# A change to a kernel

A Trainium2 kernel in raw Bass. Each change is traced through the code before it is run; then its result is given, and at the end why.

## The inputs

From the reference program:

~~~python
kernel_name = 'mk_decoder_postln_d1_seqx_r8_e80d7c'
~~~

The reference program's inputs, by name, type and shape:

~~~text
x: float32 [8, 256, 128]
ctx_1024: float32 [8, 256, 128]
L0_attn_ln_scale: float32 [128]
L0_attn_ln_bias: float32 [128]
L0_attn_qkv_kernel: float32 [128, 3, 1024]
L0_attn_out_kernel: float32 [1024, 128]
L0_xattn_Wq: float32 [128, 128]
L0_xattn_Wk: float32 [128, 128]
L0_xattn_Wv: float32 [128, 128]
L0_xattn_gru_wih: float32 [384, 128]
L0_xattn_gru_whh: float32 [384, 128]
L0_xattn_gru_bih: float32 [384]
L0_xattn_gru_bhh: float32 [384]
L0_xattn_slot_norm_w: float32 [128]
L0_xattn_input_norm_w: float32 [128]
L0_ffn_w_g: float32 [128, 8]
L0_ffn_c_fc: float32 [8, 128, 512]
L0_ffn_c_proj: float32 [8, 512, 128]
~~~

## The kernel

This version passes the check below. Parts that the changes do not touch are left out, as marked.

~~~python
from contextlib import ExitStack
import concourse.bass as bass
from concourse import mybir
F32 = mybir.dt.float32
BF16 = mybir.dt.bfloat16
I32 = mybir.dt.int32
U32 = mybir.dt.uint32
ALU = mybir.AluOpType
ACT = mybir.ActivationFunctionType
AX = mybir.AxisListType
P = 128
B8 = 8
S, B, D = 8, 256, 128
N = S * B
T = N // P
H, DH = 16, 64
HP = H // 2
SG = 4
GL = T // SG
QB = 32
ITERS = 3
E, TOPK, F = 8, 2, 512
CAP = int(TOPK * 1.25 * N / E)
CAP += CAP % 2
CT = CAP // P
NT = E * CT
FC = F // P
NOWHERE = 1 << 20
OFF = -1.0e30
NEG_INF = -1.0e9
LN_EPS, RMS_EPS, SUM_EPS, OUT_EPS = 1e-6, 1e-6, 1e-6, 1e-5
def build(nc, x, ctx_in, ln_scale, ln_bias, qkv_w, out_w, Wq, Wk, Wv, wih, whh, bih, bhh,
          slot_w, input_w, w_g, c_fc, c_proj, out):
    with ExitStack() as ctx:
        def sb(name, shape, dt=F32):
            return ctx.enter_context(nc.sbuf_tensor(name, shape, dt))
        def sem(name):
            return ctx.enter_context(nc.semaphore(name))
        ps = ctx.enter_context(nc.psum_tensor("ps", [P, 8, 512], F32))
        xg = sb("xg", [P, T, D])
        ctx_t = sb("ctx_t", [P, T, D])
        wqkv = sb("wqkv", [P, 3 * H * DH])
        wo = sb("wo", [P, HP, D])
        x1T = sb("x1T", [P, N])
        x1n = sb("x1n", [P, T, D])
        h = wqkv[:, 0:N].rearrange("p (t d) -> p t d", t=T)
        kq = sb("kq", [P, N])
        vp = sb("vp", [P, T, D])
        ident = sb("ident", [P, P])
        full_mask = sb("full_mask", [P, P])
        mask = sb("mask", [P, QB])
        ones_b = sb("ones_b", [P, P], BF16)
        not_before = sb("not_before", [P, P], BF16)
        zeros = sb("zeros", [P, 8 * D])
        lnv = sb("lnv", [P, 8])
        st = sb("st", [P, T, 6])
        mv = sb("mv", [P, T, 2])
        var = sb("var", [P, T])
        rs = sb("rs", [P, T])
        rt = sb("rt", [P, T])
        xn = sb("xn", [P, GL, D])
        lnT = sb("lnT", [P, GL * P])
        pool_a = sb("pool_a", [P, HP * 512])
        pool_k = sb("pool_k", [P, HP * GL * 2 * P])
        pool_v = sb("pool_v", [P, GL * H * DH])
        pool_p = sb("pool_p", [P, 2 * H * P])
        qT = pool_a[:, :].rearrange("p (h n) -> p h n", h=HP)
        kz = pool_k[:, :].rearrange("p (h g z n) -> p h g z n", h=HP, g=GL, z=2)
        v = pool_v[:, :].rearrange("p (g n) -> p g n", g=GL)
        pbd = pool_p[:, :].rearrange("p (r h n) -> p r h n", r=2, h=H)
# ... lines 71 to 99 left out
        at = [0]
        def carve(pool, n):
            at[0] += n
            assert at[0] <= pool.shape[1], at[0]
            return pool[:, at[0] - n:at[0]]
        e_m = carve(pool_k, 1024).rearrange("p (r m k) -> p r m k", r=2, m=2)
        vr = carve(pool_k, 4 * (D + 1)).rearrange("p (r m d) -> p r m d", r=2, m=2)
        upd = carve(pool_k, 512).rearrange("p (r t d) -> p r t d", r=2, t=2)
        updT = carve(pool_k, 512).rearrange("p (r n) -> p r n", r=2)
        trz = carve(pool_k, 1024).rearrange("p (r t d) -> p r t d", r=2, t=2)
        new = carve(pool_k, 512).rearrange("p (r t d) -> p r t d", r=2, t=2)
        sn = carve(pool_k, 512).rearrange("p (r t d) -> p r t d", r=2, t=2)
        tmp = carve(pool_k, 256).rearrange("p (t d) -> p t d", t=2)
        tmp2 = carve(pool_k, 256).rearrange("p (t d) -> p t d", t=2)
        sq_out = carve(pool_k, 8 * D)
        n_mx = sb("n_mx", [P, 2, 2])
        den = sb("den", [P, 2, 2])
        r_sum = sb("r_sum", [P, 2])
        x2 = pool_v[:, 0:T * D].rearrange("p (t c) -> p t c", t=T)
        QN = TOPK * T
        hot_lo = pool_p[:, 0:QN * P // 2].bitcast(BF16).rearrange("p (q l) -> p q l", l=P)
        rows_hi = pool_a[:, 0:QN * NT].bitcast(BF16).rearrange("p (q l) -> p q l", l=2 * NT)
        wts_hi = pool_a[:, QN * NT:QN * NT * 5 // 2].bitcast(BF16).rearrange("p (q l) -> p q l", l=3 * NT)
        at[0] = 0
        xe = carve(pool_k, 2 * CAP).rearrange("p (r j c) -> p r j c", r=2, j=CT)
        xeT = carve(pool_k, 2 * CAP).rearrange("p (r n) -> p r n", r=2)
        hT = carve(pool_k, 2 * FC * CAP).rearrange("p (r f n) -> p r f n", r=2, f=FC)
        eo = pool_a[:, 0:2 * CAP].rearrange("p (r j d) -> p r j d", r=2, j=CT)
        tile_hot = pool_v[:, T * D:T * D + QN * NT // 2].bitcast(BF16).rearrange("p (q l) -> p q l", l=NT)
        part = [xg, ctx_t]
        row_i = sb("row_i", [P, TOPK * T + 1], I32)
        row_f = sb("row_f", [P, TOPK * T + 1])
        iota_pi = sb("iota_pi", [P, P], I32)
        iota_p = sb("iota_p", [P, P])
        slot_hi = sb("slot_hi", [P, TOPK * T], I32)
        slot_lo = sb("slot_lo", [P, TOPK * T], I32)
        hi_f = sb("hi_f", [P, TOPK * T])
        lo_f = sb("lo_f", [P, TOPK * T])
        wt = sb("wt", [P, TOPK * T])
        t_row = sb("t_row", [P, NT])
        t_wt = sb("t_wt", [P, NT])
        t_tmp = sb("t_tmp", [P, NT])
        w_cut = sb("w_cut", [P, 3, TOPK * T], BF16)
        t_dst = sb("t_dst", [P, NT], I32)
        t_src = sb("t_src", [P, NT], I32)
        iota_i = sb("iota_i", [P, E], I32)
        iota_e = sb("iota_e", [P, E])
# ... lines 147 to 162 left out
        x2_rows = nc.dram_tensor("x2_rows", [N, D], F32, kind="Internal").ap()
        results = nc.dram_tensor("results", [TOPK * N, D], F32, kind="Internal").ap()
# ... lines 165 to 180 left out
        cT_full, cT_free, kq_full, kq_free, v_full, v_free = (sem(n) for n in ("cT_full", "cT_free", "kq_full", "kq_free", "v_full", "v_free"))
        x1_ready, x1T_full, x1T_free, h0_full, h0_free, x1n_ready = (sem(n) for n in (
            "x1_ready", "x1T_full", "x1T_free", "h0_full", "h0_free", "x1n_ready"))
        (sn_ready, t12_full, snh_ready, sB_full, negmax, exB, vr_ready, u_full, upd_ready, t3_full, updT_ready,
         g_full, rz_ready, npre_ready, new_ready, h_ready) = (sem(n) for n in (
             "sn_ready", "t12_full", "snh_ready", "sB_full", "negmax", "exB", "vr_ready", "u_full", "upd_ready",
             "t3_full", "updT_ready", "g_full", "rz_ready", "npre_ready", "new_ready", "h_ready"))
        r_zeroed, x2_stored, rows_a, rows_b, wts_ready, rows_full, wts_full, wts_kept, dst_ready, src_ready = (sem(n) for n in (
            "r_zeroed", "x2_stored", "rows_a", "rows_b", "wts_ready", "rows_full", "wts_full", "wts_kept", "dst_ready", "src_ready"))
        sum_ready, x2_scale, x2_low, x2_high, lg_kept = (sem(n) for n in ("sum_ready", "x2_scale", "x2_low", "x2_high", "lg_kept"))
        halves_added, y_sums = sem("halves_added"), sem("y_sums")
        lo_ready, hi_ready = sem("lo_ready"), sem("hi_ready")
        x2T_full, x2T_free, lg_full = (sem(n) for n in ("x2T_full", "x2T_free", "lg_full"))
        hot_ready, rank_full, top_ready, expt_ready = (sem(n) for n in (
            "hot_ready", "rank_full", "top_ready", "expt_ready"))
        ld_xe0, ld_xe1, ld_we0, ld_we1 = (sem(n) for n in ("ld_xe0", "ld_xe1", "ld_we0", "ld_we1"))
        ld_xe, ld_we = [ld_xe0, ld_xe1], [ld_we0, ld_we1]
        xeT_full, xeT_free, fc_full, gelu_done, pr_full, eo_ready, returned0, returned1 = (sem(n) for n in (
            "xeT_full", "xeT_free", "fc_full", "gelu_done", "pr_full", "eo_ready", "returned0", "returned1"))
        returned = [returned0, returned1]
        ld_part = [sem(f"ld_part{q}") for q in range(4)]
        y_ready, y_act = sem("y_ready"), sem("y_act")
        stored = sem("stored")
        block = ctx.enter_context(nc.Block())
        B0_ITEMS = 1 + HP + GL
        B1_ITEMS = HP + GL
        def b0_item(sg, k):
            return B0_ITEMS * sg + k
        def b1_item(sg, k):
            return B1_ITEMS * sg + k
        def wait(eng, s, value):
            if not (isinstance(value, int) and value <= 0):
                eng.wait_ge(s, value)
        def quarter(tiles, j):
            return tiles[:, 8 * (j % 2) + j // 2:8 * (j % 2) + j // 2 + 7:2, :]
        BLOCKS = ITERS * B8
        @block.sync
        def _(sp):
            def load_tokens(g0, g1, loaded):
                for g in range(g0, g1):
                    sp.dma_start(xg[:, g, :], x[:, g * 16:(g + 1) * 16, :].rearrange("s l c -> l s c")
                                 ).then_inc(loaded, 16)
            load_tokens(0, GL, ld_x)
            sp.dma_start(wqkv[:, :], qkv_w.rearrange("c t k -> c (t k)")).then_inc(ld_w, 16)
            load_tokens(GL, T, ld_x_rest)
            sp.dma_start(wo[:, :, :], out_w.rearrange("(h k) c -> k h c", k=P)).then_inc(ld_wo, 16)
            sp.dma_start(ctx_t[:, :, :], ctx_in.rearrange("s (t p) c -> p (s t) c", p=P)).then_inc(ld_ctx, 16)
            for k, w in enumerate((Wq, Wk, Wv)):
                sp.dma_start(w_nat[:, k, :], w).then_inc(ld_small, 16)
            sp.dma_start(w_nat[:, 3:6, :], wih.rearrange("(g p) c -> p g c", p=P)).then_inc(ld_small, 16)
            sp.dma_start(w_nat[:, 6:9, :], whh.rearrange("(g p) c -> p g c", p=P)).then_inc(ld_small, 16)
            for k in range(3):
                sp.dma_start(b_rows[k:k + 1, 0, :], bih.rearrange("(a n) -> a n", a=1)).then_inc(ld_bias, 16)
                sp.dma_start(b_rows[k:k + 1, 1, :], bhh.rearrange("(a n) -> a n", a=1)).then_inc(ld_bias, 16)
            sp.dma_start(wg[:, :], w_g).then_inc(ld_bias, 16)
            sp.wait_ge(zeroed, 4)
            for a in range(TOPK * N // (P * 8)):
                sp.dma_start(results[a * P * 8:(a + 1) * P * 8, :].rearrange("(p j) c -> p j c", j=8),
                             zeros[:, :].rearrange("p (j c) -> p j c", j=8)).then_inc(r_zeroed, 16)
            def load_weights(e, r, reuse):
                if reuse:
                    sp.wait_ge(pr_full, e - 1)
                sp.dma_start(cfc[:, r, :], c_fc[e]).then_inc(ld_we[r], 16)
                sp.dma_start(cpr[:, r, :, :], c_proj[e].rearrange("(f p) d -> p f d", p=P)).then_inc(ld_we[r], 16)
            load_weights(0, 0, False)
            load_weights(1, 1, False)
            for half in range(2):
                sp.wait_ge(x2_high if half else x2_low, 2)
                sp.dma_start(x2_rows[half * N // 2:(half + 1) * N // 2, :].rearrange("(t p) c -> p t c", p=P),
                             x2[:, half * T // 2:(half + 1) * T // 2, :]).then_inc(x2_stored, 16)
            for e in range(2, E):
                load_weights(e, e % 2, True)
            for r in range(2):
                sp.wait_ge(returned[r], 16 * NT // 2)
            for q in range(4):
                for k in range(TOPK):
                    sp.dma_start(part[k][:, 4 * q:4 * q + 4, :],
                                 results[k * N + q * 512:k * N + (q + 1) * 512, :].rearrange("(t p) c -> p t c", p=P)
                                 ).then_inc(ld_part[q], 16)
            out_t = out.rearrange("s (t p) c -> p (s t) c", p=P)
            for q in range(4):
                sp.wait_ge(y_act if q < 2 else y_ready, q % 2 + 1)
                sp.dma_start(out_t[:, 4 * q:4 * q + 4, :], h[:, 4 * q:4 * q + 4, :]).then_inc(stored, 16)
            sp.wait_ge(stored, 64)
        @block.gpsimd
        def _(pool):
            pool.memset(ident[:, :], 0.0).then_inc(consts, 1)
            pool.memset(full_mask[:, :], 0.0).then_inc(consts, 1)
            pool.wait_ge(consts, 2)
            pool.affine_select(out=ident[:, :], in_=ident[:, :], compare_op=ALU.not_equal, fill=1.0,
                               base=0, pattern=[[-1, P]], channel_multiplier=1).then_inc(consts, 1)
            pool.affine_select(out=full_mask[:, :], in_=full_mask[:, :], compare_op=ALU.is_ge, fill=OFF,
# ... lines 273 to 292 left out
            def link(count, ins):
                ins.then_inc(pool_link, 1)
                pool.wait_ge(pool_link, count)
# ... lines 296 to 300 left out
            pool.wait_ge(consts, 15)
            link(5, pool.tensor_scalar(b_part[:, :], b_cut[:, :], ident[0:3, 0:1], None, ALU.mult))
            for k in (1, 2):
                link(4 * k + 2, pool.tensor_tensor(b_sum[:, :], b_sum[:, :], b_cut[:, :], ALU.subtract))
                link(4 * k + 3, pool.tensor_copy(b_cut[:, :], b_sum[:, :]))
                link(4 * k + 4, pool.tensor_scalar(b_one[:, :], b_cut[:, :], ident[0:3, k:k + 1], None, ALU.mult))
                link(4 * k + 5, pool.tensor_tensor(b_part[:, :], b_part[:, :], b_one[:, :], ALU.add))
            pool.tensor_copy(bias[0:3, :], b_part[:, :]).then_inc(biases, 1)
# ... lines 309 to 313 left out
            for j in range(4):
                pool.wait_ge(h0_free, j + 1)
                pool.tensor_copy(quarter(x1n, j), quarter(h, j)).then_inc(x1n_ready, 1)
            def second_sum(b):
                pool.wait_ge(h_ready, BLOCKS - B8 + b + (2 if b < 2 else 1))
                hb = h[:, 2 * b:2 * b + 2, :]
                pool.tensor_tensor(hb, hb, x1n[:, 2 * b:2 * b + 2, :], ALU.add).then_inc(sum_ready, 1)
            for b in range(5):
                second_sum(b)
            pool.wait_ge(x2_scale, 1)
            for t in range(T // 2):
                last = pool.tensor_scalar(x2[:, t, :], h[:, t, :], mv[:, t, 0:1], rs[:, t:t + 1], ALU.subtract, ALU.mult)
                if t % 4 == 3:
                    last.then_inc(x2_low, 1)
                if t == 1:
                    second_sum(5)
                if t == 5:
                    second_sum(6)
            pool.wait_ge(hi_ready, 1)
            pool.tensor_tensor(rows_hi[:, :, 0:NT], tile_hot, row_f[:, 0:QN].unsqueeze(2).to_broadcast([P, QN, NT]),
                               ALU.mult).then_inc(rows_a, 1)
            def fetch(e, r):
                if e >= 2:
                    pool.wait_ge(xeT_full, e - 1)
                for j in range(CT):
                    c = e * CT + j
                    pool.indirect_dma_start(xe[:, r, j, :], None, x2_rows[:, :],
                                            bass.IndirectOffsetOnAxis(t_src[:, c:c + 1], 0),
                                            bounds_check=N - 1, oob_is_err=False).then_inc(ld_xe[r], 16)
            def send_back(e, r):
                pool.wait_ge(eo_ready, e + 1)
                for j in range(CT):
                    c = e * CT + j
                    pool.indirect_dma_start(results[:, :], bass.IndirectOffsetOnAxis(t_dst[:, c:c + 1], 0),
                                            eo[:, r, j, :], None, bounds_check=TOPK * N - 1, oob_is_err=False
                                            ).then_inc(returned[r], 16)
            pool.wait_ge(x2_stored, 32)
            pool.wait_ge(src_ready, 1)
            fetch(0, 0)
            fetch(1, 1)
            pool.wait_ge(r_zeroed, 16 * TOPK * N // (P * 8))
            pool.wait_ge(dst_ready, 1)
            for e in range(E):
                if e + 2 < E:
                    fetch(e + 2, e % 2)
                send_back(e, e % 2)
            for q in range(4):
                pool.wait_ge(ld_part[q], 32)
                pool.tensor_tensor(xg[:, 4 * q:4 * q + 4, :], xg[:, 4 * q:4 * q + 4, :], ctx_t[:, 4 * q:4 * q + 4, :], ALU.add
                                   ).then_inc(halves_added, 1)
        @block.tensor
        def _(pe):
            def turn_tokens(sg):
                pe.wait_ge(xn_ready, sg + 1)
                wait(pe, b0_free, b0_item(sg, 0))
                for g in range(GL):
                    last = pe.transpose(ps[:, 0, g * P:(g + 1) * P], xn[:, g, :], ident[:, :])
                last.then_inc(b0_full, 1)
            def project(sg):
                for hp in range(HP):
                    pe.wait_ge(b0_free, b0_item(sg, 1 + hp))
                    pe.matmul(ps[:, 0, :], wqkv[:, hp * P:(hp + 1) * P], lnT[:, :], start=True, stop=True
                              ).then_inc(b0_full, 1)
                    wait(pe, b1_free_dve, b1_item(sg, hp))
                    wait(pe, b1_free_act, HP * sg + hp)
                    pe.matmul(ps[:, 1, :], wqkv[:, (HP + hp) * P:(HP + hp + 1) * P], lnT[:, :],
                              start=True, stop=True).then_inc(b1_full, 1)
            def values(sg):
                for g in range(GL):
                    pe.wait_ge(b0_free, b0_item(sg, 1 + HP + g))
                    pe.matmul(ps[:, 0, :], lnT[:, g * P:(g + 1) * P], wqkv[:, 2 * H * DH:2 * H * DH + 512],
                              start=True, stop=True).then_inc(b0_full, 1)
                    pe.wait_ge(b1_free_dve, b1_item(sg, HP + g))
                    if g == 0:
                        pe.wait_ge(b1_free_act, HP * sg + HP)
                    pe.matmul(ps[:, 1, :], lnT[:, g * P:(g + 1) * P], wqkv[:, 2 * H * DH + 512:3 * H * DH],
                              start=True, stop=True).then_inc(b1_full, 1)
            def scores(sg, first, g):
# ... lines 392 to 396 left out
                for half in range(2):
                    if not (first and g == 0):
                        pe.wait_ge(s_free1 if half else s_free0, n)
                    for k in range(4):
                        hp = 4 * half + k
                        last = pe.matmul(ps[:, 2 + 2 * half + k // 2, (k % 2) * 256:(k % 2) * 256 + 256],
                                         qT[:, hp, g * P:(g + 1) * P],
                                         kz[:, hp, g, :, :].rearrange("p z n -> p (z n)"), start=True, stop=True)
                    last.then_inc(s_full1 if half else s_full0, 1)
            def weigh(sg, g, first):
                n = GL * sg + g
# ... lines 408 to 410 left out
                for half in range(2):
                    if not (first and g == 0):
                        pe.wait_ge(ctx1 if half else ctx0, n)
                        if half == 1:
                            pe.wait_ge(o_free, n)
                    for hd in range(8 * half, 8 * half + 8):
                        lo = (hd % 2) * DH
                        last = pe.matmul(ps[lo:lo + DH, 6 + half, (hd // 2 % 4) * P:(hd // 2 % 4 + 1) * P],
                                         v[:, g, hd * DH:(hd + 1) * DH], pbd[:, g % 2, hd, :],
                                         start=True, stop=True)
                    last.then_inc(pv1 if half else pv0, 1)
            def output(n):
                pe.wait_ge(ld_wo, 16)
                pe.wait_ge(ctx0, n + 1)
                pe.wait_ge(ctx1, n + 1)
                for hp in range(HP):
                    last = pe.matmul(ps[:, 7, 0:P], ctxT[:, hp, :], wo[:, hp, :], start=(hp == 0), stop=(hp == HP - 1))
                last.then_inc(o_full, 1)
            def supergroup(sg, first, final):
                project(sg)
                if not first:
                    weigh(sg - 1, 2, False)
                scores(sg, first, 0)
                if not first:
                    output(GL * sg - 2)
                    weigh(sg - 1, 3, False)
                scores(sg, first, 1)
                if not first:
                    output(GL * sg - 1)
                values(sg)
                weigh(sg, 0, first)
                scores(sg, first, 2)
                if final:
                    turn_weights()
                else:
# ... lines 446 to 450 left out
            def turn_weights():
                pe.wait_ge(ld_small, 16 * 5)
                pe.wait_ge(b0_free, b0_item(SG, 0))
                pe.matmul(ps[:, 0, 0:P], w_nat[:, 1, :], w_nat[:, 0, :], start=True, stop=True)
                for k in range(2, 5):
                    last = pe.transpose(ps[:, 0, (k - 1) * P:k * P], w_nat[:, k, :], ident[:, :])
                last.then_inc(turned_w, 1)
                pe.wait_ge(b1_free_dve, b1_item(SG, 0))
                for k in range(5, 9):
                    last = pe.transpose(ps[:, 1, (k - 5) * P:(k - 4) * P], w_nat[:, k, :], ident[:, :])
                last.then_inc(turned_w, 1)
            def turn_context(q):
                pe.wait_ge(c_scaled, q + 1)
                if q < 2:
                    pe.wait_ge(w_done_dve, 3)
                    pe.wait_ge(w_done_act, 3)
                else:
                    pe.wait_ge(cT_free, q - 1)
                for k in range(4):
                    last = pe.transpose(ps[:, q % 2, k * P:(k + 1) * P], ctx_t[:, 4 * q + k, :], ident[:, :])
                last.then_inc(cT_full, 1)
            def turn_x1(q):
                pe.wait_ge(x1_ready, q + 1)
                if q < 2:
                    pe.wait_ge(cT_free, q + 3)
                else:
                    pe.wait_ge(x1T_free, q - 1)
                for k in range(4):
                    last = pe.transpose(ps[:, q % 2, k * P:(k + 1) * P], xg[:, 4 * q + k, :], ident[:, :])
                last.then_inc(x1T_full, 1)
# ... lines 481 to 494 left out
            for q in range(4):
                pe.wait_ge(s_free1 if q >= 2 else s_free0, T)
                pe.wait_ge(w_done_dve, 3)
                pe.wait_ge(cT_free, q + 1)
# ... lines 499 to 524 left out
            def turn_slots(n, b):
                pe.wait_ge(sn_ready, n + 1)
                wait(pe, snh_ready, n)
                for t in range(2):
                    pe.transpose(ps[:, 0, t * P:(t + 1) * P], sn[:, b % 2, t, :], ident[:, :])
                for t in range(2):
                    last = pe.transpose(ps[:, 0, (2 + t) * P:(3 + t) * P], h[:, 2 * b + t, :], ident[:, :])
                last.then_inc(t12_full, 1)
            def score_slots(n, b):
                pe.wait_ge(snh_ready, n + 1)
                wait(pe, exB, n)
                for m in range(2):
                    last = pe.matmul(ps[:, 1, m * 256:(m + 1) * 256], kq[:, (2 * b + m) * P:(2 * b + m + 1) * P],
                                     snh[:, b % 4, 0:256], start=True, stop=True)
                last.then_inc(sB_full, 1)
            def update_slots(n, b):
                pe.wait_ge(vr_ready, n + 1)
                pe.wait_ge(exB, n + 1)
                wait(pe, upd_ready, n)
                for t in range(2):
                    for m in range(2):
                        last = pe.matmul(ps[:, 2, t * 256:t * 256 + D + 1], e_m[:, b % 2, m, t * P:(t + 1) * P],
                                         vr[:, b % 2, m, :], start=(m == 0), stop=(m == 1))
                last.then_inc(u_full, 1)
            def turn_updates(n, b):
                pe.wait_ge(upd_ready, n + 1)
                wait(pe, updT_ready, n)
                for t in range(2):
                    last = pe.transpose(ps[:, 3, t * P:(t + 1) * P], upd[:, b % 2, t, :], ident[:, :])
                last.then_inc(t3_full, 1)
            def gates(n, b):
                pe.wait_ge(updT_ready, n + 1)
                wait(pe, npre_ready, n - 1)
                for t in range(2):
                    bank = ps[:, 4 + 2 * (b % 2) + t, :]
                    pe.matmul(bank, ones_b[:, :], bias[:, :], start=True, stop=False)
                    pe.matmul(bank[:, 0:3 * D], updT[:, b % 2, t * P:(t + 1) * P], w_ih[:, :], start=False, stop=False)
                    last = pe.matmul(bank[:, D:4 * D], snh[:, b % 4, 256 + t * P:256 + (t + 1) * P], w_hh[:, :],
                                     start=False, stop=True)
                last.then_inc(g_full, 1)
            def step(n, k):
                if 0 <= k < BLOCKS:
                    turn_updates(n, k % 8)
                if 0 <= k + 3 < BLOCKS:
                    turn_slots(n + 3, (k + 3) % 8)
                if 0 <= k + 2 < BLOCKS:
                    score_slots(n + 2, (k + 2) % 8)
                if 0 <= k + 1 < BLOCKS:
                    update_slots(n + 1, (k + 1) % 8)
                if 0 <= k < BLOCKS:
                    gates(n, k % 8)
            pe.wait_ge(biases, 1)
            pe.wait_ge(h0_free, 4)
            for k in range(-3, 3):
                step(k, k)
            with pe.Fori(0, ITERS - 1) as it:
                for k in range(3, 11):
                    step(8 * it + k, k)
            for k in range(8 * (ITERS - 1) + 3, BLOCKS):
                step(k, k)
            def turn_x2(q):
                pe.wait_ge(x2_high if q >= 2 else x2_low, q % 2 + 1)
                for k in range(4):
                    last = pe.transpose(ps[:, q, k * P:(k + 1) * P], x2[:, 4 * q + k, :], ident[:, :])
                last.then_inc(x2T_full, 1)
            def logits(t0, t1, bank):
                pe.wait_ge(x2T_free, t1 // 4)
                for t in range(t0, t1):
                    last = pe.matmul(ps[:, bank, t * E:(t + 1) * E], x1T[:, t * P:(t + 1) * P], wg[:, :],
                                     start=True, stop=True)
                last.then_inc(lg_full, 1)
# ... lines 596 to 605 left out
            pe.matmul(ps[:, 7, 0:256], not_before[:, :], hot_flat, start=True, stop=True).then_inc(rank_full, 1)
            pe.wait_ge(rows_a, 1)
            pe.wait_ge(rows_b, 1)
            for k in range(TOPK):
                pe.wait_ge(lo_ready, k + 1)
                for q in range(k * T, (k + 1) * T):
                    last = pe.matmul(ps[:, 4, 0:2 * NT], hot_lo[:, q, :], rows_hi[:, q, :], start=(q == 0),
                                     stop=(q == QN - 1))
            last.then_inc(rows_full, 1)
            def weights_table():
                pe.wait_ge(wts_ready, 1)
                for q in range(QN):
                    last = pe.matmul(ps[:, 6, 0:3 * NT], hot_lo[:, q, :], wts_hi[:, q, :], start=(q == 0),
                                     stop=(q == QN - 1))
                last.then_inc(wts_full, 1)
            def turn_expert(pair, r, e):
                pe.wait_ge(ld_xe[r], 16 * CT * pair + 16 * CT)
                wait(pe, xeT_free, e)
                if isinstance(e, int) and e == 0:
                    pe.wait_ge(x2T_free, 4)
                for j in range(CT):
                    bank, col = divmod(j * P, 512)
                    last = pe.transpose(ps[:, bank, col:col + P], xe[:, r, j, :], ident[:, :])
                last.then_inc(xeT_full, 1)
            def expand_expert(pair, r, e):
                pe.wait_ge(ld_we[r], 32 * pair + 32)
                pe.wait_ge(xeT_free, e + 1)
                for f in range(FC):
                    wait(pe, gelu_done, FC * e + f - 1)
                    b0 = 2 + 2 * (f % 2)
                    w = cfc[:, r, f * P:(f + 1) * P]
                    pe.matmul(ps[:, b0, :], w, xeT[:, r, 0:512], start=True, stop=True)
                    pe.matmul(ps[:, b0 + 1, 0:CAP - 512], w, xeT[:, r, 512:CAP], start=True, stop=True
                              ).then_inc(fc_full, 1)
            def reduce_expert(e, r):
                pe.wait_ge(gelu_done, FC * e + FC)
                wait(pe, eo_ready, e)
                if isinstance(e, int) and e == 0:
                    pe.wait_ge(wts_kept, 1)
                for j in range(CT):
                    bank, col = divmod(j * P, 512)
                    for f in range(FC):
                        last = pe.matmul(ps[:, 6 + bank, col:col + P], hT[:, r, f, j * P:(j + 1) * P], cpr[:, r, f, :],
                                         start=(f == 0), stop=(f == FC - 1))
                last.then_inc(pr_full, 1)
            def experts(pair, final):
                for r in range(2):
                    e = 2 * pair + r
                    expand_expert(pair, r, e)
                    if isinstance(e, int) and e == 0:
                        weights_table()
                    if not (final and r == 1):
                        turn_expert(pair + r, 1 - r, e + 1)
                    reduce_expert(e, r)
            turn_expert(0, 0, 0)
            experts(0, False)
            with pe.Fori(1, E // 2 - 1) as pair:
                experts(pair, False)
            experts(E // 2 - 1, True)
        @block.vector
        def _(dve):
            links = [0]
            def link(ins, base=None):
                links[0] += 1
                ins.then_inc(dve_link, 1)
                dve.wait_ge(dve_link, links[0] if base is None else base + links[0])
            def rsqrt(base, a, y, t, guess=True, steps=3):
                if guess:
                    link(dve.tensor_scalar(t.bitcast(I32), a.bitcast(I32), 1, None, ALU.logical_shift_right), base)
                    link(dve.tensor_scalar(y.bitcast(I32), t.bitcast(I32), -1.0, float(0x5F3759DF), ALU.mult, ALU.add),
                         base)
                for _ in range(steps):
                    link(dve.tensor_tensor(t, y, y, ALU.mult), base)
                    link(dve.scalar_tensor_tensor(t, t, -0.5, a, ALU.mult, ALU.mult), base)
                    link(dve.scalar_tensor_tensor(y, t, 1.5, y, ALU.add, ALU.mult), base)
            def stats(g0, g1, src, eps):
                if src is not None:
                    for g in range(g0, g1):
                        last = dve.bn_stats(st[:, g, :], src[:, g, :])
# ... lines 685 to 692 left out
            def normalise_in(sg):
                wait(dve, b0_full, b0_item(sg - 1, 1))
                for g in range(GL):
                    n = GL * sg + g
                    last = dve.tensor_scalar(xn[:, g, :], xg[:, n, :], mv[:, n, 0:1],
                                             rs[:, n:n + 1] if isinstance(n, int) else rs[:, bass.ds(n, 1)],
                                             ALU.subtract, ALU.mult)
                last.then_inc(xn_ready, 1)
            def key_low(sg, hp):
                dve.wait_ge(b1_full, b1_item(sg, hp) + 1)
                dve.tensor_copy(kz[0:DH, hp, :, 0, :], ps[0:DH, 1, :].rearrange("p (g n) -> p g n", g=GL)
                                ).then_inc(b1_free_dve, 1)
            def value_high(sg, g):
                dve.wait_ge(b1_full, b1_item(sg, HP + g) + 1)
                dve.tensor_copy(v[:, g, 512:1024], ps[:, 1, :]).then_inc(b1_free_dve, 1)
            def diagonal(n, g, base):
                dve.wait_ge(s_full0, n + 1)
                src = ps[:, 2:4, :].rearrange("p b (h k) -> p (b h) k", h=4)
                for q in range(4):
                    r = slice(QB * q, QB * q + QB)
                    last = dve.tensor_tensor(sc[r, g % 2, 0:8, :], src[r, :, QB * q:QB * q + QB],
                                             mask[r, :].unsqueeze(1).to_broadcast([QB, 8, QB]), ALU.add)
                last.then_inc(s_free0, 1)
            def mask_high(n, g, base):
                dve.wait_ge(s_free1, n + 1)
                hi = sc[:, g % 2, 8:16, :]
                link(dve.tensor_tensor(hi, hi, mask[:, :].unsqueeze(1).to_broadcast([P, 8, QB]), ALU.add), base)
            def shift(n, g, base):
                link(dve.tensor_reduce(mx[:, :], sc[:, g % 2, :, :], AX.X, ALU.max), base)
                dve.tensor_tensor(sc[:, g % 2, :, :], sc[:, g % 2, :, :],
                                  mx[:, :].unsqueeze(2).to_broadcast([P, H, QB]), ALU.subtract).then_inc(shifted, 1)
            def divide(n, g, base):
                dve.wait_ge(exped, n + 1)
                link(dve.tensor_reduce(sm[:, :], pc[:, g % 2, :, :], AX.X, ALU.add), base)
                link(dve.reciprocal(sm[:, :], sm[:, :]), base)
                link(dve.tensor_tensor(pc[:, g % 2, :, :], pc[:, g % 2, :, :],
                                       sm[:, :].unsqueeze(2).to_broadcast([P, H, QB]), ALU.mult), base)
            def turn_blocks(n, g, reuse):
                if reuse:
                    dve.wait_ge(spread, n - 1)
                dve.transpose(pt[:, g % 2, :, :].rearrange("p h k -> p (h k)"),
                              pc[:, g % 2, :, :].rearrange("p h k -> p (h k)")).then_inc(probs, 1)
            def context_high(n):
                dve.wait_ge(pv1, n + 1)
                dve.tensor_copy(ctxT[:, 4:8, :], ps[:, 7, :].rearrange("p (h n) -> p h n", h=4)).then_inc(ctx1, 1)
            def residual(n):
                dve.wait_ge(o_full, n + 1)
                row = xg[:, n, :]
                dve.tensor_tensor(row, row, ps[:, 7, 0:P], ALU.add).then_inc(o_free, 1)
                dve.wait_ge(o_free, n + 1)
                return dve.bn_stats(st[:, n, :], row)
            def context_scale(part):
# ... lines 745 to 752 left out
                else:
                    rsqrt(None, c_var[:, :], c_r[:, :], c_rt[:, :], False, 2)
                    dve.tensor_copy(c_rt[:, :], c_r[:, :]).then_inc(c_rs, 1)
            def supergroup(sg, first, final, base):
                for hp in range(HP):
                    key_low(sg, hp)
# ... lines 759 to 837 left out
            PER = 5 * GL
# ... lines 839 to 848 left out
            def first_norm(g0, g1):
                stats(g0, g1, None, OUT_EPS)
                for g in range(g0, g1):
                    last = dve.tensor_scalar(xg[:, g, :], xg[:, g, :], mv[:, g, 0:1], rs[:, g:g + 1],
                                             ALU.subtract, ALU.mult)
                    if g % 4 == 3:
                        last.then_inc(x1_ready, 1)
# ... lines 856 to 864 left out
            def squares(t, i):
                return dve.tensor_tensor_reduce(sq_out[:, i * D:i * D + D], h[:, t, :], h[:, t, :], 1.0, 0.0,
                                                ALU.mult, ALU.add, sq[:, t:t + 1])
            def slot_scale(t0, t1, base):
                link(dve.tensor_scalar(var[:, t0:t1], sq[:, t0:t1], 1.0 / D, RMS_EPS, ALU.mult, ALU.add), base)
                rsqrt(base, var[:, t0:t1], r_h[:, t0:t1], rt[:, t0:t1])
            def normalise_slots(n, b):
                wait(dve, t12_full, n - 1)
                dve.tensor_tensor(sn[:, b % 2, :, :], h[:, 2 * b:2 * b + 2, :],
                                  r_h[:, 2 * b:2 * b + 2].unsqueeze(2).to_broadcast([P, 2, D]), ALU.mult
                                  ).then_inc(sn_ready, 1)
            def maxima(n, b):
                dve.wait_ge(sB_full, n + 1)
                wait(dve, exB, n - 1)
                dve.tensor_reduce(n_mx[:, b % 2, :], ps[:, 1, :].rearrange("p (m k) -> p m k", m=2), AX.X, ALU.max,
                                  negate=True).then_inc(negmax, 1)
            def scale_values(n, b, base):
                dve.wait_ge(exB, n + 1)
                wait(dve, u_full, n - 1)
                link(dve.reciprocal(vr[:, b % 2, :, D:D + 1], den[:, b % 2, :].unsqueeze(2)), base)
                dve.tensor_tensor(vr[:, b % 2, :, 0:D], vp[:, 2 * b:2 * b + 2, :],
                                  vr[:, b % 2, :, D:D + 1].to_broadcast([P, 2, D]), ALU.mult).then_inc(vr_ready, 1)
            def scale_updates(n, b, base):
                dve.wait_ge(u_full, n + 1)
                wait(dve, t3_full, n - 1)
                u = ps[:, 2, :].rearrange("p (t d) -> p t d", t=2)
                link(dve.tensor_scalar(r_sum[:, :], u[:, :, D], SUM_EPS, None, ALU.add), base)
                link(dve.reciprocal(r_sum[:, :], r_sum[:, :]), base)
                dve.tensor_tensor(upd[:, b % 2, :, :], u[:, :, 0:D], r_sum[:, :].unsqueeze(2).to_broadcast([P, 2, D]),
                                  ALU.mult).then_inc(upd_ready, 1)
            def candidate(n, b, base):
                dve.wait_ge(rz_ready, n + 1)
                g = ps[:, 4 + 2 * (b % 2):6 + 2 * (b % 2), :]
                link(dve.scalar_tensor_tensor(tmp, trz[:, b % 2, :, 0:D], 1.0, g[:, :, 3 * D:4 * D], ALU.add, ALU.mult), base)
                dve.scalar_tensor_tensor(new[:, b % 2, :, :], tmp, 0.5, g[:, :, 0:D], ALU.mult, ALU.add
                                         ).then_inc(npre_ready, 1)
            def blend(n, b, base, final):
                dve.wait_ge(new_ready, n + 1)
                hb = h[:, 2 * b:2 * b + 2, :]
                nb = new[:, b % 2, :, :]
                link(dve.tensor_tensor(tmp2, hb, nb, ALU.subtract), base)
                link(dve.scalar_tensor_tensor(tmp2, trz[:, b % 2, :, D:2 * D], 1.0, tmp2, ALU.add, ALU.mult), base)
                dve.scalar_tensor_tensor(hb, tmp2, 0.5, nb, ALU.mult, ALU.add).then_inc(h_ready, 1)
                if not final:
                    dve.wait_ge(h_ready, n + 1)
                    squares(2 * b, 0)
                    link(squares(2 * b + 1, 1), base)
# ... lines 912 to 931 left out
            def tiles_stats(t0, t1):
                for t in range(t0, t1):
                    last = dve.bn_stats(st[:, t, :], h[:, t, :])
                link(last)
            def second_norm(t0, t1):
                for t in range(t0, t1):
                    last = dve.tensor_scalar(x2[:, t, :], h[:, t, :], mv[:, t, 0:1], rs[:, t:t + 1],
                                             ALU.subtract, ALU.mult)
                last.then_inc(x2_high, 1)
# ... lines 941 to 968 left out
            PER_IT = 8 * (2 + 2 + 1 + 1 + 1) + 2 * 12
# ... lines 970 to 980 left out
            second_norm(12, 16)
            def top_two(t0, t1, bank, count):
                dve.wait_ge(lg_full, count)
                link(dve.tensor_copy(lg[:, t0:t1, :], ps[:, bank, t0 * E:t1 * E].rearrange("p (t e) -> p t e", e=E)))
                for t in range(t0, t1):
                    last = dve.max(v8[:, t, :], lg[:, t, :])
                link(last)
                for t in range(t0, t1):
                    last = dve.max_index(i8[:, t, :], v8[:, t, :], lg[:, t, :])
                link(last)
# ... lines 991 to 1014 left out
            dve.tensor_tensor(tile_hot, hi_f[:, :].unsqueeze(2).to_broadcast([P, QN, NT]),
                              iota_p[:, 0:NT].unsqueeze(1).to_broadcast([P, QN, NT]), ALU.is_equal).then_inc(hi_ready, 1)
            dve.wait_ge(hi_ready, 1)
            dve.tensor_scalar(rows_hi[:, :, NT:2 * NT], tile_hot, row_f[:, QN:QN + 1], None, ALU.mult).then_inc(rows_b, 1)
            for k in range(TOPK):
                half = slice(k * T, (k + 1) * T)
# ... lines 1021 to 1043 left out
            def keep_weights():
                dve.wait_ge(wts_full, 1)
                dve.tensor_reduce(t_wt[:, :], ps[:, 6, 0:3 * NT].rearrange("p (g n) -> p n g", g=3), AX.X, ALU.add
                                  ).then_inc(wts_kept, 1)
                dve.wait_ge(wts_kept, 1)
            def take_batch(e, r):
                dve.wait_ge(xeT_full, e + 1)
                src = ps[:, 0:2, :].rearrange("p b n -> p (b n)")[:, 0:CAP]
                dve.tensor_copy(xeT[:, r, :], src).then_inc(xeT_free, 1)
            def weigh_output(pair, e, r, reuse):
                dve.wait_ge(pr_full, e + 1)
                if reuse:
                    dve.wait_ge(returned[r], 16 * CT * pair)
                src = ps[:, 6:8, :].rearrange("p b n -> p (b n)")[:, 0:CAP].rearrange("p (j d) -> p j d", j=CT)
                w = t_wt[:, e * CT:(e + 1) * CT] if isinstance(e, int) else t_wt[:, bass.ds(e * CT, CT)]
                dve.tensor_tensor(eo[:, r, :, :], src, w.unsqueeze(2).to_broadcast([P, CT, D]), ALU.mult
                                  ).then_inc(eo_ready, 1)
            def experts(pair, reuse, final):
                for r in range(2):
                    e = 2 * pair + r
                    if not (final and r == 1):
                        take_batch(e + 1, 1 - r)
                    weigh_output(pair, e, r, reuse)
# ... lines 1067 to 1087 left out
        def _(act):
            def turned(sg):
                act.wait_ge(b0_full, b0_item(sg, 0) + 1)
                act.activation(lnT[:, :], ps[:, 0, :], ACT.Identity, bias=lnv[:, 1:2], scale=lnv[:, 0:1]
                               ).then_inc(b0_free, 1)
            def query(sg, hp):
                act.wait_ge(b0_full, b0_item(sg, 1 + hp) + 1)
                act.activation(qT[:, hp, :], ps[:, 0, :], ACT.Copy).then_inc(b0_free, 1)
            def key_high(sg, hp):
                act.wait_ge(b1_full, b1_item(sg, hp) + 1)
                act.activation(kz[DH:P, hp, :, 1, :], ps[DH:P, 1, :].rearrange("p (g n) -> p g n", g=GL), ACT.Copy
                               ).then_inc(b1_free_act, 1)
            def value_low(sg, g):
                act.wait_ge(b0_full, b0_item(sg, 1 + HP + g) + 1)
                act.activation(v[:, g, 0:512], ps[:, 0, :], ACT.Copy).then_inc(b0_free, 1)
            def diagonal(n, g, reuse):
                act.wait_ge(s_full1, n + 1)
                if reuse:
                    act.wait_ge(shifted, n - 1)
                src = ps[:, 4:6, :].rearrange("p b (h k) -> p (b h) k", h=4)
                for q in range(4):
                    r = slice(QB * q, QB * q + QB)
                    last = act.activation(sc[r, g % 2, 8:16, :], src[r, :, QB * q:QB * q + QB], ACT.Copy)
                last.then_inc(s_free1, 1)
            def exponent(n, g, reuse):
                act.wait_ge(shifted, n + 1)
                if reuse:
                    act.wait_ge(probs, n - 1)
                act.activation(pc[:, g % 2, :, :], sc[:, g % 2, :, :], ACT.Exp, scale=float(DH) ** -0.5
                               ).then_inc(exped, 1)
            def expand(n, g, reuse, quadrants=range(4)):
                act.wait_ge(probs, n + 1)
                if reuse:
                    act.wait_ge(pv1, n - 1)
                for q in quadrants:
                    r = slice(QB * q, QB * q + QB)
                    last = act.activation(pbd[r, g % 2, :, QB * q:QB * q + QB], pt[r, g % 2, :, :], ACT.Copy)
                if 3 in quadrants:
                    last.then_inc(spread, 1)
            def context_low(n):
                act.wait_ge(pv0, n + 1)
                act.activation(ctxT[:, 0:4, :], ps[:, 6, :].rearrange("p (h n) -> p h n", h=4), ACT.Copy
                               ).then_inc(ctx0, 1)
            def supergroup(sg, first, final):
                for hp in range(HP):
                    query(sg, hp)
# ... lines 1134 to 1178 left out
            def keep_context(q):
                act.wait_ge(cT_full, q + 1)
                act.activation(cT[:, 512 * q:512 * q + 512], ps[:, q % 2, :], ACT.Copy).then_inc(cT_free, 1)
# ... lines 1182 to 1207 left out
            def keep_turned(n, b):
                act.wait_ge(t12_full, n + 1)
                act.activation(snh[:, b % 4, :], ps[:, 0, :], ACT.Copy).then_inc(snh_ready, 1)
            def exponents(n, b):
                act.wait_ge(negmax, n + 1)
                wait(act, u_full, n - 1)
                wait(act, vr_ready, n - 1)
                for m in range(2):
                    last = act.activation(e_m[:, b % 2, m, :], ps[:, 1, m * 256:(m + 1) * 256], ACT.Exp,
                                          bias=n_mx[:, b % 2, m:m + 1], accum_out=den[:, b % 2, m:m + 1])
                last.then_inc(exB, 1)
            def keep_updates(n, b):
                act.wait_ge(t3_full, n + 1)
                act.activation(updT[:, b % 2, :], ps[:, 3, 0:256], ACT.Copy).then_inc(updT_ready, 1)
            def half_tanh(n, b):
                act.wait_ge(g_full, n + 1)
                wait(act, h_ready, n - 1)
                act.activation(trz[:, b % 2, :, :], ps[:, 4 + 2 * (b % 2):6 + 2 * (b % 2), D:3 * D], ACT.Tanh, scale=0.5
                               ).then_inc(rz_ready, 1)
            def new_tanh(n, b):
                act.wait_ge(npre_ready, n + 1)
                act.activation(new[:, b % 2, :, :], new[:, b % 2, :, :], ACT.Tanh).then_inc(new_ready, 1)
            def step(n, k):
                if 0 <= k < BLOCKS:
                    keep_updates(n, k % 8)
                if 0 <= k - 1:
                    half_tanh(n - 1, (k - 1) % 8)
                if 0 <= k + 3 < BLOCKS:
                    keep_turned(n + 3, (k + 3) % 8)
                if 0 <= k - 1:
                    new_tanh(n - 1, (k - 1) % 8)
                if 0 <= k + 2 < BLOCKS:
                    exponents(n + 2, (k + 2) % 8)
# ... lines 1241 to 1252 left out
            act.activation(lnv[:, 5:6], lnv[:, 0:1], ACT.Gelu)
            def gelu(pair, r, e):
                for f in range(FC):
                    act.wait_ge(fc_full, FC * e + f + 1)
                    wait(act, pr_full, e - 1)
                    b0 = 2 + 2 * (f % 2)
                    src = ps[:, b0:b0 + 2, :].rearrange("p b n -> p (b n)")[:, 0:CAP]
                    act.activation(hT[:, r, f, :], src, ACT.Gelu).then_inc(gelu_done, 1)
            def experts(pair):
                for r in range(2):
                    gelu(pair, r, 2 * pair + r)
# ... lines 1264 to 1271 left out
_INS = ['x', 'ctx_1024', 'L0_attn_ln_scale', 'L0_attn_ln_bias', 'L0_attn_qkv_kernel', 'L0_attn_out_kernel',
# ... lines 1273 to 1275 left out
def kernel(**inputs):
# ... lines 1277 to 1281 left out
    for name in _INS:
        a = np.ascontiguousarray(inputs[name])
        arrays[f"in_{name}"] = a
        args.append(nc.dram_tensor(f"in_{name}", a.shape, mybir.dt.from_np(a.dtype), kind="ExternalInput").ap())
    args.append(nc.dram_tensor("out", (S, B, D), F32, kind="ExternalOutput").ap())
# ... lines 1287 to 1290 left out
~~~

## The check

Each version is built for the chip and then run in the instruction-level simulator with its race detector on. The run must end, and the outputs must be finite and agree with the reference within bounds. A version can fail by a data race, a semaphore race, a deadlock, NaN or inf, wrong values, a read of memory that it has not written, or a refusal by the build. The simulator fills memory that was never written with NaN and refuses most reads of bytes that still belong to an earlier tile. The race detector takes semaphore waits and drains, with what follows from them, as order. Queue order serves between TensorE's matmuls and transposes, except in the row-tile case below; on another engine it does not order a compute instruction's write after an earlier compute instruction's read, whatever the distance. It also counts as data races, when nothing orders them, two engines on one PSUM bank and 32-partition quadrant, reads included; two matmuls from different row tiles of one tiling mode into one bank and quadrant; and two Pool instructions in which different Q7 cores both read or both write the same 16 partitions, the cores being counted from each operand's start partition. A wait on an engine's compute instruction covers its earlier compute instructions. Most reads of SBUF or PSUM bytes last written under another tensor's name are refused, padding included.

## Change 1, to the kernel above

~~~diff
--- before.py
+++ after.py
@@ -42,10 +42,11 @@
         wqkv = sb("wqkv", [P, 3 * H * DH])
         wo = sb("wo", [P, HP, D])
         x1T = sb("x1T", [P, N])
-        x1n = sb("x1n", [P, T, D])
         h = wqkv[:, 0:N].rearrange("p (t d) -> p t d", t=T)
-        kq = sb("kq", [P, N])
-        vp = sb("vp", [P, T, D])
+        pool_x = sb("pool_x", [P, 3 * T * D])
+        kq = pool_x[:, 0:N]
+        vp = pool_x[:, N:2 * N].rearrange("p (t d) -> p t d", t=T)
+        x1n = pool_x[:, 2 * N:3 * N].rearrange("p (t d) -> p t d", t=T)
         ident = sb("ident", [P, P])
         full_mask = sb("full_mask", [P, P])
         mask = sb("mask", [P, QB])
@@ -121,7 +122,7 @@
         rows_hi = pool_a[:, 0:QN * NT].bitcast(BF16).rearrange("p (q l) -> p q l", l=2 * NT)
         wts_hi = pool_a[:, QN * NT:QN * NT * 5 // 2].bitcast(BF16).rearrange("p (q l) -> p q l", l=3 * NT)
         at[0] = 0
-        xe = carve(pool_k, 2 * CAP).rearrange("p (r j c) -> p r j c", r=2, j=CT)
+        xe = pool_x[:, 0:NT * D].rearrange("p (j c) -> p j c", j=NT)
         xeT = carve(pool_k, 2 * CAP).rearrange("p (r n) -> p r n", r=2)
         hT = carve(pool_k, 2 * FC * CAP).rearrange("p (r f n) -> p r f n", r=2, f=FC)
         eo = pool_a[:, 0:2 * CAP].rearrange("p (r j d) -> p r j d", r=2, j=CT)
@@ -332,14 +333,11 @@
             pool.wait_ge(hi_ready, 1)
             pool.tensor_tensor(rows_hi[:, :, 0:NT], tile_hot, row_f[:, 0:QN].unsqueeze(2).to_broadcast([P, QN, NT]),
                                ALU.mult).then_inc(rows_a, 1)
-            def fetch(e, r):
-                if e >= 2:
-                    pool.wait_ge(xeT_full, e - 1)
-                for j in range(CT):
-                    c = e * CT + j
-                    pool.indirect_dma_start(xe[:, r, j, :], None, x2_rows[:, :],
+            def fetch(e):
+                for c in range(e * CT, (e + 1) * CT):
+                    pool.indirect_dma_start(xe[:, c, :], None, x2_rows[:, :],
                                             bass.IndirectOffsetOnAxis(t_src[:, c:c + 1], 0),
-                                            bounds_check=N - 1, oob_is_err=False).then_inc(ld_xe[r], 16)
+                                            bounds_check=N - 1, oob_is_err=False).then_inc(ld_xe[e % 2], 16)
             def send_back(e, r):
                 pool.wait_ge(eo_ready, e + 1)
                 for j in range(CT):
@@ -349,14 +347,15 @@
                                             ).then_inc(returned[r], 16)
             pool.wait_ge(x2_stored, 32)
             pool.wait_ge(src_ready, 1)
-            fetch(0, 0)
-            fetch(1, 1)
+            AHEAD = 4
+            for e in range(AHEAD):
+                fetch(e)
             pool.wait_ge(r_zeroed, 16 * TOPK * N // (P * 8))
             pool.wait_ge(dst_ready, 1)
             for e in range(E):
-                if e + 2 < E:
-                    fetch(e + 2, e % 2)
                 send_back(e, e % 2)
+                if e + AHEAD < E:
+                    fetch(e + AHEAD)
             for q in range(4):
                 pool.wait_ge(ld_part[q], 32)
                 pool.tensor_tensor(xg[:, 4 * q:4 * q + 4, :], xg[:, 4 * q:4 * q + 4, :], ctx_t[:, 4 * q:4 * q + 4, :], ALU.add
@@ -625,7 +624,8 @@
                     pe.wait_ge(x2T_free, 4)
                 for j in range(CT):
                     bank, col = divmod(j * P, 512)
-                    last = pe.transpose(ps[:, bank, col:col + P], xe[:, r, j, :], ident[:, :])
+                    last = pe.transpose(ps[:, bank, col:col + P], xe[:, e * CT + j, :] if isinstance(e, int) else
+                                        xe[:, bass.ds(e * CT + j, 1), :], ident[:, :])
                 last.then_inc(xeT_full, 1)
             def expand_expert(pair, r, e):
                 pe.wait_ge(ld_we[r], 32 * pair + 32)
~~~

### Trace

1. The hunks in order.
 - Hunk 1: `x1n`, `kq` and `vp` stop being tensors of their own. They become slices of `pool_x` [P, 6144]: kq 0:2048, vp 2048:4096, x1n 4096:6144.
 - Hunk 2: `xe` leaves `pool_k` for `pool_x[:, 0:NT * D]`, with one place per slot tile. `xeT` and `hT` move down in `pool_k`.
 - Hunk 3: `fetch(e)` loses `pool.wait_ge(xeT_full, e - 1)`, writes `xe[:, c, :]`, and increments `ld_xe[e % 2]`.
 - Hunk 4: four fetches go out ahead. In the loop `send_back(e, e % 2)` now comes before `fetch(e + AHEAD)`.
 - Hunk 5: the transpose reads `xe[:, e * CT + j, :]`, or `xe[:, bass.ds(e * CT + j, 1), :]` inside Fori.

2. Sizes. N = 2048, CAP = int(2*1.25*2048/8) = 640, CT = 5, NT = 40. `pool_x` holds 3*16*128 = 6144 words, exactly the sum of the three old tensors, so SBUF use does not grow. `xe` takes 40*128 = 5120 words and fits. In `pool_k` (8*4*2*128 = 8192 words), xeT is now 0:1280 and hT is 1280:6400. The carve assertion holds.

3. Are the kq, vp and x1n bytes free when `xe` is written? Tiles 0..15 lie on kq, 16..31 on vp, and 32..39 on x1n tiles 0..7. The first fetch stands behind `pool.wait_ge(x2_stored, 32)`. That store follows `x2_low` and `x2_high`, both computed from the final `h`. The PE's last kq read feeds `sB_full`, then `negmax`, `exB`, `u_full`, and on through the gates to `new_ready` and `h_ready`. DVE's vp read feeds `vr_ready` and then `u_full`. The x1n tiles 0..7 are read by Pool in `second_sum(0..3)`, each with `.then_inc(sum_ready, 1)`. The consumer of `sum_ready` is in left-out lines, but Pool's x2 scaling of the same tiles waits on `x2_scale`, and `x2_low` covers earlier Pool instructions. SP waits for it before storing. The reuse is ordered as far as the printed lines show.

4. Name and initialisation. All four views belong to `pool_x`, so no read crosses a tensor name. If an out-of-range index skips a row, the bytes underneath are old finite kq, vp or x1n values under the same name. The x1n tiles are all written by the four `quarter` copies, and x1T/kq/vp were already consumed in full. No NaN source appears here.

5. The moved hT and xeT. xeT now covers e_m and the start of vr. hT covers the rest of vr, then upd, updT, trz, new, sn, tmp, tmp2 and part of sq_out (1280..6400). Those belong to the slot iterations, whose last results all lead to `h_ready`, then x2, then the fetch, before `xeT_full` and `fc_full` exist. The tensor name is still `pool_k`. No conflict.

6. Does the Pool order deadlock? send_back(0) needs `eo_ready` 1. That needs expert 0 reduced, with turn_expert for expert 1 before it, fed by fetch(1). fetch(4) follows and is needed only when PE is in expert 3. send_back(3) precedes fetch(7), which PE needs in expert 6. Nothing loops back.

7. The removed wait protected two things. One was the reuse of an xe place, and that need is gone: every c from 0 to 39 has its own columns. The other was the count on `ld_xe[r]`. Question: does any increment from a later expert reach the semaphore before PE's wait for an earlier one?
 - PE waits `pe.wait_ge(ld_xe[r], 16 * CT * pair + 16 * CT)`: expert 0 needs ld_xe0 >= 80, expert 2 needs 160, expert 4 needs 240, expert 6 needs 320.
 - Before the change, fetch(2) stood behind `xeT_full >= 1`, which expert 0's transposes raise after their own wait of 80. At that wait only expert 0's five DMAs could have counted.

8. First trips with the new code. Pool issues fetch(0): c = 0..4, five DMAs into ld_xe0, +80 in all. fetch(1): c = 5..9, ld_xe1. fetch(2): c = 10..14, ld_xe0 again, up to 160. fetch(3): c = 15..19, ld_xe1. No wait stands between these calls. So when PE waits for ld_xe0 >= 80, ten DMAs worth 160 may be in flight. Does queue order save this? The DMA page of the Trainium skill says DMAs are not ordered even through the same engine, that the 16 engines finish independently, and warns that two DMAs in flight on one semaphore let a later one's early increments fill an earlier one's count. For instance, 64 from c = 0..3, 10 from c = 4 and 6 from c = 10 make 80 while part of `xe[:, 4, :]` has not landed. The wait can be met by different increments, and the transpose then reads bytes under write.

9. Middle and last trips. Expert 2's wait of 160 comes after expert 0's reduction in the Fori or just before it; Pool may issue fetch(4) once `eo_ready` is 1, while fetch(2) is not known to be complete. The ambiguity remains. Expert 1 on ld_xe1 with fetch(3) has the same fault at 80. At expert 6 the wait of 320 equals the full total of ld_xe0, so it alone is exact; the same goes for expert 7.

10. Do other DMA semaphores in this kernel take such partial waits? `x2_stored` is awaited at its total of 32, `r_zeroed` at its total, and `ld_we[r]` loads are gated by `pr_full`. `returned[r]` is gated because `eo_ready` for the next use of r follows its wait. So the fetches are newly different in kind.

11. The dynamic operand. `xe[:, bass.ds(e * CT + j, 1), :]` is [P, 1, D], with a contiguous innermost run of 128 and partitions in dim 0. The hardware encoding allows it: an SBUF operand in fp32 at an aligned start. Whether `transpose` accepts the extra unit dim beside a [P, 128] output and `ident` is a builder check; the Trainium skill does not say. `rs[:, bass.ds(n, 1)]` only shows the register slice itself in use, so a small risk of refusal stays open.

12. Weighing. Space, aliasing, names and progress close. The fault present whatever the timing is the shared `ld_xe[r]` count: PE's wait for 80 can be met from expert 0's or expert 2's fetches. The unordered read of `xe` against its DMA write follows from that same wait, so the semaphore finding should be met first. A build refusal for the 3-D operand ranks lower, being only possible. The forecast is a semaphore race at expert 0's wait on `ld_xe[0]`.

Verdict before the run: it fails with a semaphore race (chance of passing: 6 in 100).

### Result

The version was refused by the build.

~~~text
AssertionError: a register-held lhsT / LDWEIGHTS address is not supported with float32 operands
  line 363, in build: @block.tensor
  line 663, in _: experts(pair, False)
  line 658, in experts: turn_expert(pair + r, 1 - r, e + 1)
  line 627, in turn_expert: last = pe.transpose(ps[:, bank, col:col + P], xe[:, e * CT + j, :] if isinstance(e, int) else
~~~

## Trying a fix

The build refuses a float32 stationary operand whose address sits in a register. Line 663 is `experts(pair, False)` under `pe.Fori(1, E // 2 - 1)`, so `pair` and `e = 2 * pair + r` are registers. At line 658, `turn_expert(pair + r, 1 - r, e + 1)` passes one on. Line 627, rewritten by hunk 5, then uses `xe[:, bass.ds(e * CT + j, 1), :]`, where the old `xe[:, r, j, :]` was static. Step 11 doubted only the unit dim. The repair must give static addresses while keeping 40 places. Unrolling this two-pair loop on the PE does that; staging a copy would add work. Steps 7 and 8 hold too: `fetch(0)` and `fetch(2)` share `ld_xe[0]` before PE's wait for 80, as `fetch(1)` and `fetch(3)` share `ld_xe[1]`. Four semaphores for the four fetches ahead would cure that.

~~~diff
--- before.py
+++ after.py
@@ -196,5 +196,5 @@
             "hot_ready", "rank_full", "top_ready", "expt_ready"))
         ld_xe0, ld_xe1, ld_we0, ld_we1 = (sem(n) for n in ("ld_xe0", "ld_xe1", "ld_we0", "ld_we1"))
-        ld_xe, ld_we = [ld_xe0, ld_xe1], [ld_we0, ld_we1]
+        ld_xe, ld_we = [ld_xe0, ld_xe1, sem("ld_xe2"), sem("ld_xe3")], [ld_we0, ld_we1]
         xeT_full, xeT_free, fc_full, gelu_done, pr_full, eo_ready, returned0, returned1 = (sem(n) for n in (
             "xeT_full", "xeT_free", "fc_full", "gelu_done", "pr_full", "eo_ready", "returned0", "returned1"))
@@ -338,5 +338,5 @@
                     pool.indirect_dma_start(xe[:, c, :], None, x2_rows[:, :],
                                             bass.IndirectOffsetOnAxis(t_src[:, c:c + 1], 0),
-                                            bounds_check=N - 1, oob_is_err=False).then_inc(ld_xe[e % 2], 16)
+                                            bounds_check=N - 1, oob_is_err=False).then_inc(ld_xe[e % 4], 16)
             def send_back(e, r):
                 pool.wait_ge(eo_ready, e + 1)
@@ -619,5 +619,5 @@
                 last.then_inc(wts_full, 1)
             def turn_expert(pair, r, e):
-                pe.wait_ge(ld_xe[r], 16 * CT * pair + 16 * CT)
+                pe.wait_ge(ld_xe[e % 4], 16 * CT * (e // 4) + 16 * CT)
                 wait(pe, xeT_free, e)
                 if isinstance(e, int) and e == 0:
@@ -625,6 +625,5 @@
                 for j in range(CT):
                     bank, col = divmod(j * P, 512)
-                    last = pe.transpose(ps[:, bank, col:col + P], xe[:, e * CT + j, :] if isinstance(e, int) else
-                                        xe[:, bass.ds(e * CT + j, 1), :], ident[:, :])
+                    last = pe.transpose(ps[:, bank, col:col + P], xe[:, e * CT + j, :], ident[:, :])
                 last.then_inc(xeT_full, 1)
             def expand_expert(pair, r, e):
@@ -660,5 +659,5 @@
             turn_expert(0, 0, 0)
             experts(0, False)
-            with pe.Fori(1, E // 2 - 1) as pair:
+            for pair in range(1, E // 2 - 1):
                 experts(pair, False)
             experts(E // 2 - 1, True)
~~~

With integer `e`, every transpose address is static. Experts 0 to 3 wait for 80 on separate semaphores, and experts 4 to 7 for 160. `fetch(e + 4)` follows `send_back(e)`, whose `eo_ready` wait comes after PE's wait for expert `e`, so its increments are ordered behind that wait. Remaining risks are the vector and scalar blocks, not yet built with the `pool_x` views, and a left-out line that orders its reuse. Two more semaphores should fit. Chance of passing: 86 in 100.

The patched version passed the check.

The patched version passed, though it was not run on a chip. The patch cures the refusal: every `xe` tile the transposes read now has a constant address. The 40 places and four fetches ahead stay; the PE's rolled expert loop is given up. The four semaphores were not tested alone, so the pass does not prove that two would have raced.

## Why change 1 failed

The rule that decides is the builder's own, as its message states it: a float32 operand in the lhsT place needs an address fixed at build time. The TensorE page of the Trainium skill gives a transpose as `in.T @ identity`, which puts the input there. Before the change `r` and `j` stayed Python numbers even inside the Fori, so on these lines only semaphore counts depended on the register.

On a chip. The build refuses this version, so no program exists and nothing reaches a chip.

The trace in hindsight. Step 11 went wrong. It said without support "The hardware encoding allows it: an SBUF operand in fp32 at an aligned start" and kept doubt only for the extra unit dim, citing `rs[:, bass.ds(n, 1)]`, a VectorE operand. It never asked which matmul operand the transpose input becomes. Step 12 then ranked a race above a refusal, though a refusal comes before any run.

Step 5 says "part of sq_out"; the carve puts it at 5124:6148, wholly inside hT's 1280:6400.

The shared-count fault of steps 7 and 8 follows from the code, but no run showed it. The increments of `fetch(2)` were ordered neither after PE's wait for 80 nor after the increments which that wait counts. In the patched version `fetch(e + 4)`, the next user of the same semaphore, is issued only after PE's wait for expert `e`.

To carry over. When a buffer index inside a Fori changes from a Python number to the loop register, check which operand it addresses and its dtype: the build refuses a float32 lhsT operand, a transpose's input included, at a register-held address. Weigh such a refusal before any race.
